# A change to a kernel

A Trainium2 kernel in raw Bass. Each change is traced through the code before it is run; then its result is given, and at the end why.

## The inputs

From the reference program:

~~~python
kernel_name = 'mk_early_fusion_d4_tok_img768_r4_f5456f'
~~~

The reference program's inputs, by name, type and shape:

~~~text
x: float32 [16, 1, 256, 256]
txt: float32 [16, 128, 192]
L0_tok_w: float32 [192, 1024]
L0_tok_b: float32 [192]
L0_attn_Wq: float32 [192, 192]
L0_attn_Wk: float32 [192, 192]
L0_attn_Wv: float32 [192, 192]
L0_ffn_router_w: float32 [8, 192]
L0_ffn_Wg: float32 [8, 768, 192]
L0_ffn_Wu: float32 [8, 768, 192]
L0_ffn_Wd: float32 [8, 192, 768]
L1_attn_Wqkv: float32 [576, 192]
L1_attn_Wproj: float32 [192, 192]
L1_attn_bproj: float32 [192]
L1_attn_s_q: float32 []
L1_attn_s_k: float32 []
L1_attn_s_v: float32 []
L1_attn_s_attn: float32 []
L1_attn_s_after: float32 []
L1_ffn_Wr: float32 [16, 192]
L1_ffn_W1: float32 [16, 192, 768]
L1_ffn_b1: float32 [16, 768]
L1_ffn_W2: float32 [16, 768, 192]
L1_ffn_b2: float32 [16, 192]
L2_attn_W_qkv: float32 [192, 576]
L2_attn_W_proj: float32 [192, 192]
L2_attn_b_proj: float32 [192]
L2_attn_gamma: float32 [192]
L2_attn_beta: float32 [192]
L2_attn_random_features: float32 [64, 16]
L2_ffn_weights_in: float32 [21, 192]
L2_ffn_weights_out: float32 [21, 192]
L3_attn_w_qkv: float32 [576, 192]
L3_attn_w_proj: float32 [192, 192]
L3_attn_b_proj: float32 [192]
L3_ffn_phi: float32 [64, 16, 192]
L3_ffn_ln_g: float32 [64, 192]
L3_ffn_ln_b: float32 [64, 192]
L3_ffn_w1: float32 [64, 192, 384]
L3_ffn_b1: float32 [64, 384]
L3_ffn_w2: float32 [64, 384, 192]
L3_ffn_b2: float32 [64, 192]
~~~

## The kernel

This version passes the check below. Parts that the changes do not touch are left out, as marked.

~~~python
from contextlib import ExitStack
import numpy as np
import concourse.bass as bass
from concourse import mybir
F32 = mybir.dt.float32
BF16 = mybir.dt.bfloat16
I32 = mybir.dt.int32
U32 = mybir.dt.uint32
ALU = mybir.AluOpType
ACT = mybir.ActivationFunctionType
AXX = mybir.AxisListType.X
B, N, D = 16, 192, 192
H2 = 96
TILES = 2 * B
T = B * N
LANES = 2
TURNS = B // LANES
HEADS, DH = 12, 16
GROUPS = 3
ROUND = 12582912.0
EPS = 1e-5
def ds(start, size):
    return bass.ds(start, size)
class Core:
    def __init__(self, nc, ctx):
        self.nc, self.ctx, self.sems = nc, ctx, []
        self.h = self.sb("h", [H2, TILES, D])
        self.cent = self.sb("cent", [H2, TILES, D])
# ... lines 29 to 31 left out
    def sb(self, name, shape, dt=F32, ctx=None):
        return (ctx or self.ctx).enter_context(self.nc.sbuf_tensor(name, shape, dt))
    def ps(self, name, shape, ctx, dt=F32):
        return ctx.enter_context(self.nc.psum_tensor(name, shape, dt))
# ... lines 36 to 46 left out
def embed(k, patchesT, tok_wT, tok_b, txt, visits):
    nc, h = k.nc, k.h
    PF, PT = 1024, 64
    FC = PF // 128
# ... lines 51 to 53 left out
        bias = k.sb("tok_bias", [1, D], ctx=ctx)
        zeros = k.sb("tok_zeros", [128, 8 * D], ctx=ctx)
# ... lines 56 to 60 left out
        src = patchesT.rearrange("(c p) t -> p c t", p=128)
# ... lines 62 to 111 left out
def norm_stats(k, name, src=None):
# ... lines 113 to 116 left out
        both, apart, squares, spread, within, var, std, warm = (
            k.sb(f"{name}_{x}", [H2, TILES], ctx=ctx) for x in ("both", "apart", "squares", "spread", "within", "var", "std", "warm"))
# ... lines 119 to 146 left out
def normed_rows(k, out, b):
    for t in range(2):
        at = ds(b * 2 + t, 1)
        last = k.nc.vector.tensor_scalar(out[:, t:t + 1, :], k.h[:, at, :], k.mean[:, at], k.rstd[:, at],
                                         ALU.subtract, ALU.mult)
    return last
def turn(pe, k, out, rows):
    for dh in range(2):
        for th in range(2):
            last = pe.transpose(out[:, dh * N + th * H2:dh * N + th * H2 + H2],
                                rows[:, th, dh * H2:dh * H2 + H2], k.ident[0:H2, 0:H2])
    return last
def split2(x):
    return x.rearrange("p (a n) -> p a n", a=2)
# ... lines 161 to 163 left out
        wq, wk, wv = (k.sb(f"a0_w{x}", [H2, 2, D], ctx=ctx) for x in "qkv")
        def lanes(name, shape, dt=F32):
            return [k.sb(f"a0_{name}{u}", shape, dt, ctx=ctx) for u in range(LANES)]
        rows, xT, qT, kT, v = (lanes(x, [H2, 2, D]) for x in ("rows", "xT", "qT", "kT", "v"))
        prob, probT = (lanes(x, [H2, 2, N]) for x in ("prob", "probT"))
        nmax, psum_, den, rden = (lanes(x, [H2, 2]) for x in ("nmax", "psum", "den", "rden"))
        bank = [[k.ps(f"a0_bank{u}{j}", [128, 512], ctx) for j in range(4)] for u in range(LANES)]
        S = {x: k.sem(f"a0_{x}") for x in (
            "w_in", "rows", "turned", "xT", "qkv", "qT", "kT", "v", "scores", "nmax", "prob", "probs_turned",
            "probT", "out", "den", "rden", "added")}
# ... lines 174 to 241 left out
                    nc.vector.tensor_copy(kT[u][:], view(u, 2)).then_inc(S["kT"], 1)
# ... lines 243 to 248 left out
                    nc.vector.tensor_scalar(den[u][:], psum_[u][:], float(D) ** 0.5, None, ALU.mult).then_inc(S["den"], 1)
# ... lines 250 to 260 left out
FC = FF // 128
# ... lines 262 to 270 left out
        rows = [k.sb(f"{name}_rows{u}", [H2, 2, D], ctx=ctx) for u in range(SCORE_LANES)]
        xT = [k.sb(f"{name}_xT{u}", [H2, 2, D], ctx=ctx) for u in range(SCORE_LANES)]
        pT = [k.ps(f"{name}_pT{u}", [128, 512], ctx) for u in range(SCORE_LANES)]
        pL = [p[0:H2, 2 * D:2 * D + 2 * E] for p in pT]
        w_in, rowed, turned, copied, kept, scored, logged, added = (
            k.sem(f"{name}_{x}") for x in ("w_in", "rowed", "turned", "copied", "kept", "scored", "logged", "row_added"))
# ... lines 277 to 341 left out
        gap, e, den, rden = (small(x) for x in ("gap", "e", "den", "rden"))
# ... lines 343 to 348 left out
        before = k.ps(f"{name}_before", [128, 512], ctx)
        total = k.ps(f"{name}_total", [128, 512], ctx)
        step, counted, to_exp, exped, masked, summed = (
            k.sem(f"{name}_{x}") for x in ("step", "counted", "to_exp", "exped", "masked", "summed"))
# ... lines 353 to 453 left out
def add_expert_biases(k, name, gate, b2, E, on_gpsimd=None):
    nc, h = k.nc, k.h
    with ExitStack() as ctx:
        w = k.sb(f"{name}_b2", [E, D], ctx=ctx)
        rows = [k.sb(f"{name}_g{u}", [H2, 2, E], ctx=ctx) for u in range(ML)]
# ... lines 459 to 461 left out
        w_in, rowed, turned, copied, summed = (k.sem(f"{name}_g{x}") for x in ("w_in", "rowed", "turned", "copied", "summed"))
# ... lines 463 to 515 left out
def experts(k, name, visits, answers, expert_of, E, w_in1, w_in2, w_down, b1):
# ... lines 517 to 520 left out
    with ExitStack() as ctx:
# ... lines 522 to 525 left out
        bias = None if gated else two("b1_", [128, FC])
        rows, xT = two("vrows", [128, RC, D]), two("vxT", [H2, 2, ROWS])
# ... lines 528 to 532 left out
        loaded = [k.sem(f"{name}_loaded{r}") for r in range(2)]
# ... lines 534 to 536 left out
        turned, copied, lifted, gates, hidden, lowered, outed = (
            k.sem(f"{name}_v{x}") for x in ("turned", "copied", "lifted", "gates", "hidden", "lowered", "outed"))
# ... lines 539 to 575 left out
            def step(i, ahead):
                for r in range(2):
                    n = i * 2 + r
                    pe.wait_ge(loaded[r], (i + 1) * 32)
                    pe.wait_ge(copied, n + 1)
                    for j in range(FC):
                        pe.wait_ge(hidden, (n + 2) * FC + j + 1)
                        for a, w in enumerate((w1, w2) if gated else (w1,)):
                            for d in range(2):
                                last = pe.matmul(pg[j % 3][:, a * ROWS:(a + 1) * ROWS], w[r][:, d, j * 128:(j + 1) * 128],
                                                 xT[r][:, d, :], start=(d == 0), stop=(d == 1))
                        last.then_inc(lifted, 1)
                if ahead:
                    for r in range(2):
                        turn_rows(i + 1, r)
                for r in range(2):
                    n = i * 2 + r
                    pe.wait_ge(down_loaded[r], i * 16 + 16)
                    pe.wait_ge(hidden, (n + 3) * FC + 3)
                    pe.wait_ge(outed, n + 1)
                    for c in range(RC):
                        for j in range(FC):
                            last = pe.matmul(po[r][:, c * D:c * D + D], hid[r][:, j, c * 128:c * 128 + 128],
                                             wd[r][:, j, :], start=(j == 0), stop=(j == FC - 1))
                    last.then_inc(lowered, 1)
# ... lines 601 to 604 left out
        def _(act):
# ... lines 606 to 609 left out
            def step(i, ahead):
                for r in range(2):
                    n = i * 2 + r
                    for j in range(FC):
                        act.wait_ge(lifted, (n + 2) * FC + j + 1)
                        if gated:
                            act.wait_ge(hidden, (n + 2) * FC + j + 2)
                            nc.scalar.activation(silu[j % 2][:], pg[j % 3][:, 0:ROWS], ACT.Silu).then_inc(gates, 1)
                        else:
                            nc.scalar.activation(hid[r][:, j, :], pg[j % 3][:, 0:ROWS], ACT.Gelu,
                                                 bias=bias[r][:, j:j + 1]).then_inc(hidden, 1)
                if ahead:
                    keep_turned(i + 1)
                for r in range(2):
                    act.wait_ge(outed, 2 + i * 2 + r + 1)
                    act.dma_start(answers[ds((i * 2 + r) * ROWS, ROWS), :].rearrange("(c p) d -> p c d", p=128),
                                  out[r][:]).then_inc(stored[r], 16)
# ... lines 627 to 648 left out
def collect(k, name, answers, wts, place_of, parts=4):
    nc, h = k.nc, k.h
    with ExitStack() as ctx:
        got = [k.sb(f"{name}_got{r}", [H2, TILES, D], ctx=ctx) for r in range(2)]
        come = [k.sem(f"{name}_come{p}") for p in range(parts)]
        scaled, added = k.sem(f"{name}_scaled"), k.sem(f"{name}_added")
# ... lines 655 to 691 left out
PAD = GROUPS * 128
VA = DH + 1
def thirds(bank):
    return bank[:].rearrange("p b (a n) -> p (b a) n", n=256)[:, 0:GROUPS, 0:N]
def times_turned(pe, out, turned_rows, w):
    for t in range(2):
        for d in range(2):
            last = pe.matmul(out[:, t, :], turned_rows[:, d, t * H2:t * H2 + H2], w[:, d, :],
                             start=(d == 0), stop=(d == 1))
    return last
def attention1(k, wqk_src, wv_src, wproj_src, bias_src, steps_src):
# ... lines 703 to 705 left out
    with ExitStack() as ctx:
        def one(name, shape, dt=F32):
            return k.sb(f"a1_{name}", shape, dt, ctx=ctx)
        def ring(n, name, shape, dt=F32):
            return [one(f"{name}{r}", shape, dt) for r in range(n)]
        wqk, wv, wp, bias = one("wqk", [H2, 2, 2 * PAD]), one("wv", [H2, 2, D]), one("wp", [128, GROUPS, D]), one("bias", [H2, D])
        s = one("s", [128, 5])
        inv, fac = one("inv", [128, 5]), one("fac", [128, 4])
        rows, xT = one("rows", [H2, 2, D]), one("xT", [H2, 2, D])
# ... lines 715 to 717 left out
        at_s, at_c, at = ring(A_RING, "at_s", [H2, 2 * N]), ring(L_RING, "at_c", [H2, 2 * N]), ring(L_RING, "at", [H2, 2 * N], BF16)
# ... lines 719 to 723 left out
        S = {x: k.sem(f"a1_{x}") for x in (
            "loaded", "cleared", "consts", "biased", "rows", "turned", "xT", "v_in", "v_scaled", "v_clipped", "v",
            "qk_in", "qk_scaled", "qk_clipped", "qk", "scores", "at_scaled", "at_clipped", "at", "weighed",
            "o_scaled", "o_clipped", "o", "projected", "added")}
        block = ctx.enter_context(nc.Block())
        both = split2(turns[0:H2, 0:2 * D])
        def all_steps(engine, step):
            step(0, 0, True, False, True)
            with engine.Fori(0, (B - 4) // 2) as i:
                step(i * 2 + 1, 1, True, True, True)
                step(i * 2 + 2, 0, True, True, True)
            step(B - 3, 1, True, True, True)
            step(B - 2, 0, True, True, True)
            step(B - 1, 1, True, True, False)
            step(B, 0, False, True, False)
# ... lines 739 to 757 left out
        def _(pe):
# ... lines 759 to 772 left out
            def step(n, u, front, back, ahead):
                if front:
                    pe.wait_ge(S["qk"], n + 1)
                for hd in range(HEADS):
# ... lines 777 to 782 left out
                    if ahead and hd == 0:
                        pe.wait_ge(S["rows"], n + 2)
                        if back:
                            pe.wait_ge(S["added"], n)
                        pe.wait_ge(S["v_scaled"], n + 1)
                        turn(pe, k, turns[0:H2], rows).then_inc(S["turned"], 1)
                    if ahead and 2 <= hd < 2 + 2 * GROUPS:
# ... lines 790 to 792 left out
                        if hd == 1 + 2 * GROUPS:
                            last.then_inc(S["qk_in"], 1)
                            times_turned(pe, both, xT, wv).then_inc(S["v_in"], 1)
                    if front and hd in (7, 11):
                        pe.wait_ge(S["at"], n * HEADS + hd - 3)
                        if back and hd == 7:
                            pe.wait_ge(S["o_scaled"], n)
# ... lines 800 to 806 stand in the diff
                        for t in range(2):
                            for g in range(GROUPS):
                                last = pe.matmul(both[:, t, :], o[:, g, t * H2:t * H2 + H2], wp[:, g, :],
                                                 start=(g == 0), stop=(g == GROUPS - 1))
                        last.then_inc(S["projected"], 1)
                if front:
                    pe.wait_ge(S["at"], n * HEADS + HEADS)
                    weigh(u, GROUPS - 1)
            pe.wait_ge(S["loaded"], 80)
            pe.wait_ge(S["rows"], 1)
            turn(pe, k, turns[0:H2], rows).then_inc(S["turned"], 1)
# ... lines 818 to 822 left out
            times_turned(pe, both, xT, wv).then_inc(S["v_in"], 1)
            all_steps(pe, step)
        @block.scalar
        def _(act):
            def keep_x(n):
                act.wait_ge(S["turned"], n + 1)
                nc.scalar.activation(xT[:], both, ACT.Copy).then_inc(S["xT"], 1)
# ... lines 830 to 837 left out
            def step(n, u, front, back, ahead):
                for hd in range(HEADS):
                    if front:
                        act.wait_ge(S["scores"], n * HEADS + hd + 1)
                        act.wait_ge(S["at_clipped"], n * HEADS + hd + 1)
                        nc.scalar.activation(at_s[hd % A_RING][:], s_bank[0:H2, hd % S_RING, 0:2 * N], ACT.Relu,
                                             scale=fac[0:H2, 1:2]).then_inc(S["at_scaled"], 1)
                    if ahead and hd == 0:
                        keep_x(n + 1)
                    if back and hd == 2:
                        act.wait_ge(S["weighed"], 2 + n * GROUPS)
                        nc.scalar.activation(o_s[:], thirds(o_bank), ACT.Identity, scale=fac[:, 3:4]).then_inc(S["o_scaled"], 1)
                    if ahead and hd == 8:
                        scale_qk(n + 1)
                        scale_v(n + 1)
# ... lines 853 to 858 left out
        def _(dve):
# ... lines 860 to 863 left out
            def clip_qk(n):
                dve.wait_ge(S["qk_scaled"], n + 1)
                clipped(qk_c[:], qk_s[:]).then_inc(S["qk_clipped"], 1)
# ... lines 867 to 869 left out
            def round_v(n, u):
                dve.wait_ge(S["v_clipped"], n + 1)
                rounded(v[u][:, :, :, 0:DH], v_c[:].rearrange("p t (h e) -> p t h e", h=HEADS)).then_inc(S["v"], 1)
            def round_qk(n, u):
# ... lines 874 to 878 left out
                last.then_inc(S["qk"], 1)
            def unshift(n, u, hd):
                dve.wait_ge(S["at_clipped"], A_RING + n * HEADS + hd + 1)
                r = (HEADS * u + hd) % L_RING
                nc.vector.tensor_scalar(at[r][:], at_c[r][:], ROUND, None, ALU.subtract).then_inc(S["at"], 1)
# ... lines 884 to 889 stand in the diff
                        dve.wait_ge(S["at_scaled"], S_RING + n * HEADS + hd + 1)
                        nc.vector.tensor_scalar(at_c[(HEADS * u + hd) % L_RING][:], at_s[hd % A_RING][:], TOP, ROUND,
# ... lines 892 to 894 left out
                    if back and hd == 4:
                        dve.wait_ge(S["o_scaled"], n)
                        clipped(o_c[:], o_s[:]).then_inc(S["o_clipped"], 1)
                    if ahead and hd == 6 and (not isinstance(n, int) or n < B - 2):
                        dve.wait_ge(S["turned"], n + 2)
                        normed_rows(k, rows, n + 2).then_inc(S["rows"], 1)
                    if back and hd == 5:
# ... lines 902 to 909 stand in the diff
                if ahead:
                    clip_v(n + 1)
                if back:
                    dve.wait_ge(S["projected"], n)
                    dve.wait_ge(S["biased"], n)
                    hb = h[:, ds(n * 2 - 2, 2), :]
                    nc.vector.scalar_tensor_tensor(out=hb, in0=both, scalar=s[0:H2, 4:5], in1=hb,
                                                   op0=ALU.mult, op1=ALU.add).then_inc(S["added"], 1)
                if ahead:
                    round_v(n + 1, w)
            dve.wait_ge(S["loaded"], 80)
            for c, (of, ahead) in enumerate((("weighed", 2), ("at_scaled", S_RING), ("at_clipped", A_RING), ("added", 1))):
                nc.vector.memset(o_c[:, 0, c:c + 1], 0.0).then_inc(S[of], ahead)
            nc.vector.reciprocal(inv[:], s[:]).then_inc(S["consts"], 1)
            dve.wait_ge(S["consts"], 1)
            nc.vector.tensor_scalar(fac[:, 0:1], s[:, 0:1], s[:, 1:2], DH ** -0.5 / N, ALU.mult, ALU.mult)
# ... lines 926 to 929 left out
            normed_rows(k, rows, 0).then_inc(S["rows"], 1)
# ... lines 931 to 936 left out
def attention3(k, wqk_src, wv_src, wproj_src):
# ... lines 938 to 940 left out
    with ExitStack() as ctx:
        wqk = k.sb("a3_wqk", [H2, 2, 2 * PAD], ctx=ctx)
        wv = k.sb("a3_wv", [H2, 2, D], ctx=ctx)
        wp = k.sb("a3_wp", [128, GROUPS, D], ctx=ctx)
        def two(name, shape):
            return [k.sb(f"a3_{name}{u}", shape, ctx=ctx) for u in range(2)]
        rows, xT = two("rows", [H2, 2, D]), two("xT", [H2, 2, D])
# ... lines 948 to 954 left out
        raw, rden, oT = (k.sb(f"a3_{x}", [128, GROUPS, N], ctx=ctx) for x in ("raw", "rden", "oT"))
# ... lines 956 to 959 left out
        S = {x: k.sem(f"a3_{x}") for x in (
            "loaded", "cleared", "preset", "rows", "turned", "xT", "q_in", "k_in", "v_in", "q", "k", "v", "scores", "low",
            "low_turned", "q_low", "scoresT", "prob", "out", "raw", "spread", "rden", "oT", "projected", "added")}
        block = ctx.enter_context(nc.Block())
        both = split2(turns[0:H2, 0:2 * D])
        def all_steps(engine, step):
            step(0, 0, True, False, False, True)
            step(1, 1, True, True, False, True)
            with engine.Fori(0, (B - 4) // 2) as i:
                step(i * 2 + 2, 0, True, True, True, True)
                step(i * 2 + 3, 1, True, True, True, True)
            step(B - 2, 0, True, True, True, True)
            step(B - 1, 1, True, True, True, False)
            step(B, 0, False, True, True, False)
            step(B + 1, 1, False, False, True, False)
# ... lines 975 to 1081 left out
        def _(act):
# ... lines 1083 to 1085 left out
            def keep_kv(n, u):
                act.wait_ge(S["k_in"], n + 1)
                for j in range(4):
                    at = slice(32 * j, 32 * j + 32)
                    nc.scalar.activation(k_head[u][at, 3 * j:3 * j + 3, :], thirds(t_bank)[at], ACT.Identity,
                                         bias=seventeenth[at, :]).then_inc(S["k"], 1)
# ... lines 1092 to 1095 left out
            def step(n, u, front, back, late, ahead):
                w = 1 - u
                for hd in range(HEADS):
                    if back:
                        act.wait_ge(S["scoresT"], (n - 1) * HEADS + hd + 1)
                        nc.scalar.activation(probT[hd % P_RING][:], t_bank[0:H2, hd % T_RING, 0:2 * N], ACT.Exp,
                                             scale=SCALE).then_inc(S["prob"], 1)
                    if ahead and hd == 6:
                        keep_x(n + 1, w)
                if back:
                    act.wait_ge(S["out"], n)
                    nc.scalar.activation(raw[:], thirds(o_bank), ACT.Copy).then_inc(S["raw"], 1)
                if ahead:
                    keep_kv(n + 1, w)
# ... lines 1110 to 1115 left out
        def _(dve):
# ... lines 1117 to 1119 left out
            def step(n, u, front, back, late, ahead):
                w = 1 - u
                if ahead:
                    normed_rows(k, rows[w], n + 1).then_inc(S["rows"], 1)
                for hd in range(HEADS):
                    if front:
                        dve.wait_ge(S["scores"], n * HEADS + hd + 1)
                        nc.vector.tensor_reduce(low[:, :, hd % 3 * 4 + hd // 3, DH], split2(s_bank[0:H2, hd % S_RING, 0:2 * N]),
                                                AXX, ALU.max, negate=True).then_inc(S["low"], 1)
                    if late and hd == 5:
                        dve.wait_ge(S["projected"], n - 1)
                        hb = h[:, ds(n * 2 - 4, 2), :]
                        nc.vector.tensor_tensor(hb, both, hb, ALU.add).then_inc(S["added"], 1)
                if front:
                    dve.wait_ge(S["low_turned"], n + 1)
                    nc.vector.tensor_tensor(q_low[:], q[:], s_bank[:, :, 0:N], ALU.add).then_inc(S["q_low"], 1)
                if ahead:
                    keep_q(n + 1)
                if back:
                    dve.wait_ge(S["spread"], n)
                    nc.vector.reciprocal(rden[:], thirds(o_bank)).then_inc(S["rden"], 1)
                    dve.wait_ge(S["rden"], n)
                    nc.vector.tensor_tensor(oT[:], raw[:], rden[:], ALU.mult).then_inc(S["oT"], 1)
            nc.vector.tensor_reduce(seventeenth[:], k.ident[:, DH:128:32], AXX, ALU.add).then_inc(S["preset"], 1)
            nc.vector.tensor_copy(pick[:].rearrange("p (j e) -> p j e", e=32),
                                  k.ident[:, DH:128:32].unsqueeze(2).broadcast_to([128, 4, 32])).then_inc(S["preset"], 1)
            dve.wait_ge(S["preset"], 4)
            normed_rows(k, rows[0], 0).then_inc(S["rows"], 1)
            keep_q(0)
            all_steps(dve, step)
# ... lines 1150 to 1302 stand in the diff
        gamma = k.sb("gamma", [H2, D], ctx=ctx)
        beta = k.sb("beta", [H2, D], ctx=ctx)
        scaled = k.sb("an_scaled", [H2, TILES, D], ctx=ctx)
        loaded, scaled_, moved, grown = (k.sem(f"an_{x}") for x in ("loaded", "scaled_up", "moved", "grown"))
# ... lines 1307 to 1309 left out
        def _(sp):
            sp.dma_start(gamma[:], gamma_src.broadcast_to([H2, D])).then_inc(loaded, 16)
            sp.dma_start(beta[:], beta_src.broadcast_to([H2, D])).then_inc(loaded, 16)
        @block.gpsimd
        def _(pool):
            pool.wait_ge(loaded, 32)
# ... lines 1316 to 1339 left out
def walk_tree(k, logits, coeff):
    nc = k.nc
    LAST = NODES - 1
    with ExitStack() as ctx:
# ... lines 1344 to 1347 left out
        step, gelued = k.sem("tree_step"), k.sem("tree_gelued")
# ... lines 1349 to 1353 left out
        def _(dve):
# ... lines 1355 to 1364 left out
            first, level = 0, 0
            while first <= LAST:
# ... lines 1367 to 1383 left out
                first, level = 2 * first + 1, level + 1
# ... lines 1385 to 1403 left out
RING = 4
XA = D + 1
def slots_prepare(k, phiT, xnT, phi, token_low):
    nc = k.nc
    EPS_PHI = 1e-6
    with ExitStack() as ctx:
        sq = k.sb("sp_sq", [H2, 2, SLOTS], ctx=ctx)
        norm, root, scale = (k.sb(f"sp_{x}", [H2, 2, PER], ctx=ctx) for x in ("norm", "root", "scale"))
        rows = [k.sb(f"sp_rows{u}", [H2, 2, D], ctx=ctx) for u in range(LANES)]
        xT = [k.sb(f"sp_xT{u}", [H2, 2, D], ctx=ctx) for u in range(LANES)]
        low = [k.sb(f"sp_low{u}", [H2, 2], ctx=ctx) for u in range(LANES)]
        bank = [k.ps(f"sp_bank{u}", [128, 4, 512], ctx) for u in range(LANES)]
        S = {x: k.sem(f"sp_{x}") for x in ("loaded", "squared", "normed", "step", "rooted", "scaled", "ones", "rows",
                                          "turned", "xT", "kept", "logits", "low", "spread", "spread_kept")}
# ... lines 1418 to 1466 left out
            nc.vector.tensor_reduce(scale[:], sq[:].rearrange("c a (n p) -> c a p n", p=PER), AXX, ALU.add).then_inc(S["step"], 1)
# ... lines 1468 to 1488 left out
def slots_ffn(k, a):
    nc, h, cent = k.nc, k.h, k.cent
    with ExitStack() as ctx:
# ... lines 1492 to 1495 left out
        def lanes(name, shape, n=SL):
            return [k.sb(f"s_{name}{u}", shape, ctx=ctx) for u in range(n)]
# ... lines 1498 to 1508 left out
        xT = lanes("xT", [H2, 2, N])
# ... lines 1510 to 1516 left out
        rows = [y[0:H2, :, 0:D] for y in ys]
        bank = [k.ps(f"s_bank{u}", [128, 2, 512], ctx) for u in range(SL)]
        S = {x: k.sem(f"s_{x}") for x in (
            "small", "ones", "cleared", "quarter", "xT", "rows", "logits", "slot_low", "c_shifted", "dispT", "disp_turned",
            "disp", "slots", "step", "aggr", "var", "rstd", "normed", "normed_turned", "rowsT",
            "affine", "lifted", "hid", "lowered", "outT", "yT", "comb", "y_turned", "ys", "summed",
            "added", "finish")}
        loaded = [k.sem(f"s_loaded{r}") for r in range(RING)]
        block = ctx.enter_context(nc.Block())
        def pair(u, j, rows=128, n=N):
# ... lines 1527 to 1548 left out
                        nc.gpsimd.tensor_copy(xT[u][:], xnT[:, :, ds((i * SL + u) * N, N)]).then_inc(S["xT"], 1)
# ... lines 1550 to 1633 left out
        def _(act):
            act.wait_ge(S["small"], 64)
            act.wait_ge(S["ones"], SL)
            with act.Fori(0, QUARTERS) as q:
                nc.scalar.activation(warm[:], half[:, 0:1], ACT.Exp)
                with act.Fori(0, B // SL) as i:
                    for u in range(SL):
                        n = q * B + i * SL + u
                        act.wait_ge(S["c_shifted"], n + 1)
                        for c in range(QC):
                            last = nc.scalar.activation(dispT[u][:, c, :], pair(u, 0)[:, c, :], ACT.Exp,
                                                        bias=slot_low[u][:, c:c + 1], accum_out=ssum[u][:, c:c + 1])
# ... lines 1646 to 1757 left out
                        nc.vector.tensor_tensor(total[:, at], total[:, at], got[:, :, D], ALU.add).then_inc(S["added"], 1)
# ... lines 1759 to 1772 left out
def build(nc, a, out, stages=99, inject=None):
    with ExitStack() as ctx:
        k = Core(nc, ctx)
        rows = tiles_of(16) * ROWS
        visits = nc.dram_tensor("visits", (rows, D), F32, kind="Internal").ap()
        steps = [
# ... lines 1779 to 1782 left out
            lambda: moe(k, "f0", 8, visits, a["L0_ffn_router_wT"], a["L0_ffn_WgT"], a["L0_ffn_WuT"], a["L0_ffn_WdT"], None, None),
            lambda: norm_stats(k, "n2"),
            lambda: attention1(k, a["L1_attn_WqkT"], a["L1_attn_WvT"], a["L1_attn_WprojT"], a["L1_attn_bproj"], a["L1_attn_steps"]),
# ... lines 1786 to 1792 stand in the diff
            lambda: tree_ffn(k, a["L2_ffn_weights_inT"], a["L2_ffn_weights_out"]),
            lambda: norm_stats(k, "n7"),
            lambda: attention3(k, a["L3_attn_WqkT"], a["L3_attn_WvT"], a["L3_attn_WprojT"]),
# ... lines 1796 to 1800 left out
        for step in steps[:stages]:
# ... lines 1802 to 1810 left out
def layout(x):
# ... lines 1812 to 1828 left out
    def padded(w):
        z = np.zeros((2 * HEADS, 32, D), w.dtype)
        z[:, 0:DH] = w.reshape(2 * HEADS, DH, D)
        return z.reshape(2 * PAD, D).T
    for at, qkv, proj in (("L1_attn", "Wqkv", "Wproj"), ("L3_attn", "w_qkv", "w_proj")):
        w = x[f"{at}_{qkv}"]
        a[f"{at}_WqkT"] = padded(w[0:2 * D].reshape(2, 4, GROUPS, DH, D).transpose(0, 2, 1, 3, 4).reshape(2 * D, D))
        a[f"{at}_WvT"] = w[2 * D:].T
        w = np.zeros((HEADS, 32, D), x[f"{at}_{proj}"].dtype)
        w[:, 0:DH] = x[f"{at}_{proj}"].T.reshape(HEADS, DH, D)
        if at == "L3_attn":
            w[0, DH] = x["L3_attn_b_proj"]
        a[f"{at}_WprojT"] = w.reshape(HEADS * 32, D)
    a["L1_attn_bproj"] = x["L1_attn_bproj"].reshape(1, D)
    a["L2_attn_Wqkv"], a["L2_attn_Wproj"] = x["L2_attn_W_qkv"], x["L2_attn_W_proj"]
# ... lines 1844 to 1854 stand in the diff
    for n in ("w1", "w2"):
        a[n] = x[f"L3_ffn_{n}"]
    for n, c in (("ln_g", H2), ("ln_b", H2), ("b1", 128), ("b2", H2)):
        w = x[f"L3_ffn_{n}"]
        a[n] = w.reshape(EXPERTS3, -1, c).transpose(2, 1, 0)
    a["L1_attn_steps"] = np.stack([x[f"L1_attn_{n}"] for n in ("s_q", "s_k", "s_v", "s_attn", "s_after")]).reshape(1, 5)
    return {n: np.ascontiguousarray(v) for n, v in a.items()}
def kernel(**inputs):
# ... lines 1863 to 1866 left out
    aps = {n: nc.dram_tensor(f"in_{n}", v.shape, mybir.dt.from_np(v.dtype), kind="ExternalInput").ap()
# ... lines 1868 to 1872 left out
~~~

## The check

Each version is built for the chip and then run in the instruction-level simulator with its race detector on. The run must end, and the outputs must be finite and agree with the reference within bounds. A version can fail by a data race, a semaphore race, a deadlock, NaN or inf, wrong values, a read of memory that it has not written, or a refusal by the build. The simulator fills memory that was never written with NaN and refuses most reads of bytes that still belong to an earlier tile.

## Change 1, to the kernel above

~~~diff
--- before.py
+++ after.py
@@ -800,7 +800,7 @@
                         if hd == 7:
                             pe.wait_ge(S["v"], n + 1)
                         weigh(u, (hd - 7) // 4)
-                    if back and hd == 9:
+                    if back and hd == 10:
                         pe.wait_ge(S["o"], n)
                         if ahead:
                             pe.wait_ge(S["v_scaled"], n + 2)
@@ -884,6 +884,8 @@
             def step(n, u, front, back, ahead):
                 w = 1 - u
                 for hd in range(HEADS):
+                    if ahead and hd == 9:
+                        clip_qk(n + 1)
                     if front:
                         if hd % 4 == 0:
                             dve.wait_ge(S["weighed"], n * GROUPS + hd // 4 + 1)
@@ -902,8 +904,6 @@
                         dve.wait_ge(S["o_clipped"], n)
                         rounded(o[:], o_c[:]).then_inc(S["o"], 1)
                     if ahead and hd == 9:
-                        clip_qk(n + 1)
-                    if ahead and hd == 10:
                         round_qk(n + 1, w)
                 if front:
                     unshift(n, u, HEADS - 1)
@@ -1150,153 +1150,178 @@
 FEATURES = 64
 HALF_HEADS = HEADS // 2
 PAIRS = HEADS // 2
-def attention2(k, wqkv_src, feat_src, wproj_src, bias_src):
+def attention2(k, wqkv_src, feat_src, halves_src, wproj_src, bias_src):
     nc, cent = k.nc, k.cent
     EPS_N = 1e-6 * FEATURES
     with ExitStack() as ctx:
-        w = k.sb("a2_w", [H2, 2, 3 * D], ctx=ctx)
-        wp = k.sb("a2_wp", [H2, 2, D], ctx=ctx)
-        bias = k.sb("a2_bias", [H2, D], ctx=ctx)
-        feat = k.sb("a2_feat", [H2, HALF_HEADS * FEATURES], ctx=ctx)
-        less = k.sb("a2_less", [H2, HALF_HEADS * FEATURES], ctx=ctx)
-        def lanes(name, shape, dt=F32):
-            return [k.sb(f"a2_{name}{u}", shape, dt, ctx=ctx) for u in range(LANES)]
-        rows, xT, qT, kT, q2, k2 = (lanes(x, [H2, 2, D]) for x in ("rows", "xT", "qT", "kT", "q2", "k2"))
-        v = lanes("v", [H2, 2, HEADS, VA])
-        qp = lanes("qp", [128, PAIRS, N])
-        kp = lanes("kp", [H2, 2, HEADS * FEATURES])
-        kv = lanes("kv", [128, PAIRS, 2 * VA])
-        den, rden = lanes("den", [H2, 2, HEADS]), lanes("rden", [H2, 2, HEADS])
-        o, oT, y = lanes("o", [H2, 2, D]), lanes("oT", [H2, 2, D]), lanes("y", [H2, 2, D])
-        bank = [k.ps(f"a2_bank{u}", [128, 4, 512], ctx) for u in range(LANES)]
+        def one(name, shape):
+            return k.sb(f"a2_{name}", shape, ctx=ctx)
+        w, wp, bias = one("w", [H2, 2, 3 * D]), one("wp", [H2, 2, D]), one("bias", [H2, D])
+        feat, minus_half = one("feat", [128, HALF_HEADS * FEATURES]), one("minus_half", [H2, 32])
+        rows, xT, v = one("rows", [H2, 2, D]), one("xT", [H2, 2, D]), one("v", [H2, 2, HEADS, VA])
+        qk, squares = one("qk", [128, 2, 2, N]), one("squares", [H2, 2, 2, N])
+        qp, kp = one("qp", [128, PAIRS, N]), one("kp", [H2, 2, HEADS * FEATURES])
+        kv = one("kv", [128, PAIRS, 2 * VA])
+        den, rden = one("den", [H2, 2, HEADS]), one("rden", [H2, 2, HEADS])
+        o, oT = one("o", [H2, 2, D]), one("oT", [H2, 2, D])
+        front = k.ps("a2_front", [128, 6, 512], ctx)
+        back = k.ps("a2_back", [128, 2, 512], ctx)
         S = {x: k.sem(f"a2_{x}") for x in (
-            "loaded", "preset", "rows", "turned", "xT", "qkv", "copied", "q_feat", "qp", "k_feat", "kp", "kv_sums",
-            "kv", "out", "den", "rden", "o", "o_turned", "oT", "projected", "y")}
+            "loaded", "preset", "rows", "based", "turned", "xT", "qkv", "squares", "v", "lengths", "lengths_kept",
+            "q_feat", "qp", "k_feat", "kp", "kv_sums", "kv", "out", "den", "rden", "o", "o_turned", "oT", "projected", "added")}
         block = ctx.enter_context(nc.Block())
-        def both(u, j):
-            return split2(bank[u][0:H2, j, 0:2 * D])
-        def sums(u):
-            return bank[u][0:H2, 1, 0:2 * HEADS * VA].rearrange("p (t h e) -> p t h e", t=2, h=HEADS)
+        def both(bank, j):
+            return split2(bank[0:H2, j, 0:2 * D])
+        sums = back[0:H2, 1, 0:2 * HEADS * VA].rearrange("p (t h e) -> p t h e", t=2, h=HEADS)
+        def all_steps(engine, step):
+            step(0, True, False, True)
+            with engine.Fori(0, B - 2) as i:
+                step(i + 1, True, True, True)
+            step(B - 1, True, True, False)
+            step(B, False, True, False)
         @block.sync
         def _(sp):
             sp.dma_start(w[:], halves(wqkv_src)).then_inc(S["loaded"], 16)
             sp.dma_start(wp[:], halves(wproj_src)).then_inc(S["loaded"], 16)
             sp.dma_start(bias[:], bias_src.broadcast_to([H2, D])).then_inc(S["loaded"], 16)
-            sp.dma_start(feat[:], feat_src[0]).then_inc(S["loaded"], 16)
-            sp.dma_start(less[:], feat_src[1]).then_inc(S["loaded"], 16)
+            sp.dma_start(feat[:], feat_src).then_inc(S["loaded"], 16)
+            sp.dma_start(minus_half[:], halves_src).then_inc(S["loaded"], 16)
         @block.gpsimd
         def _(pool):
-            for u in range(LANES):
-                nc.gpsimd.memset(v[u][:], 1.0).then_inc(S["preset"], 1)
-                nc.gpsimd.memset(kv[u][:], 0.0).then_inc(S["preset"], 1)
+            nc.gpsimd.memset(v[:], 1.0).then_inc(S["preset"], 1)
+            nc.gpsimd.memset(kv[:], 0.0).then_inc(S["preset"], 1)
+            pool.wait_ge(S["loaded"], 80)
+            with pool.Fori(0, B) as n:
+                pool.wait_ge(S["rows"], n + 1)
+                nc.gpsimd.tensor_tensor(cent[:, ds(n * 2, 2), :], rows[:], bias[:].unsqueeze(1).broadcast_to([H2, 2, D]),
+                                        ALU.add).then_inc(S["based"], 1)
         @block.tensor
         def _(pe):
-            pe.wait_ge(S["loaded"], 80)
-            with pe.Fori(0, TURNS) as i:
-                for u in range(LANES):
-                    pe.wait_ge(S["rows"], i * LANES + u + 1)
-                    turn(pe, k, bank[u][0:H2, 0, :], rows[u]).then_inc(S["turned"], 1)
-                for u in range(LANES):
-                    pe.wait_ge(S["xT"], i * LANES + u + 1)
+            def step(n, first, second, ahead):
+                pe.wait_ge(S["kp"], n + 1)
+                if first:
+                    pe.wait_ge(S["rows"], n + 1)
+                    turn(pe, k, front[0:H2, 3, :], rows).then_inc(S["turned"], 1)
+                if second:
+                    pe.wait_ge(S["v"], n)
+                    for pair in range(PAIRS):
+                        for m in range(2):
+                            last = pe.matmul(back[:, 0, pair * 2 * VA:(pair + 1) * 2 * VA],
+                                             kp[:, m, pair * 128:pair * 128 + 128],
+                                             v[:, m, 2 * pair:2 * pair + 2, :].rearrange("p h e -> p (h e)"),
+                                             start=(m == 0), stop=(m == 1))
+                    last.then_inc(S["kv_sums"], 1)
+                if first:
+                    pe.wait_ge(S["xT"], n + 1)
                     for j in range(2):
                         for e in range(2):
                             for d in range(2):
                                 c = j * D + e * H2
-                                pe.matmul(both(u, j)[:, e, :], w[:, d, c:c + H2], xT[u][:, d, :],
+                                pe.matmul(both(front, j)[:, e, :], w[:, d, c:c + H2], xT[:, d, :],
                                           start=(d == 0), stop=(d == 1))
-                    times_turned(pe, both(u, 2), xT[u], w[:, :, 2 * D:3 * D]).then_inc(S["qkv"], 1)
-                for u in range(LANES):
-                    pe.wait_ge(S["copied"], i * LANES + u + 1)
-                    for pair in range(PAIRS):
-                        e, c = pair // 3, pair % 3 * 128
-                        out = bank[u][:, pair // 2, pair % 2 * N:pair % 2 * N + N]
-                        pe.matmul(out, feat[:, c:c + 128], qT[u][:, e, :], start=True, stop=False)
-                        last = pe.matmul(out, less[:, c:c + 128], q2[u][:, e, :], start=False, stop=True)
-                    last.then_inc(S["q_feat"], 1)
-                for u in range(LANES):
-                    pe.wait_ge(S["qp"], i * LANES + u + 1)
-                    for t in range(2):
-                        for e in range(2):
-                            out = bank[u][0:H2, 2 * t + e, 0:384]
-                            pe.matmul(out, kT[u][:, e, t * H2:t * H2 + H2], feat[:], start=True, stop=False)
-                            last = pe.matmul(out, k2[u][:, e, t * H2:t * H2 + H2], less[:], start=False, stop=True)
-                    last.then_inc(S["k_feat"], 1)
-                for u in range(LANES):
-                    pe.wait_ge(S["kp"], i * LANES + u + 1)
-                    for pair in range(PAIRS):
-                        for m in range(2):
-                            last = pe.matmul(bank[u][:, 0, pair * 2 * VA:(pair + 1) * 2 * VA],
-                                             kp[u][:, m, pair * 128:pair * 128 + 128],
-                                             v[u][:, m, 2 * pair:2 * pair + 2, :].rearrange("p h e -> p (h e)"),
-                                             start=(m == 0), stop=(m == 1))
-                    last.then_inc(S["kv_sums"], 1)
-                for u in range(LANES):
-                    pe.wait_ge(S["kv"], i * LANES + u + 1)
+                    times_turned(pe, both(front, 2), xT, w[:, :, 2 * D:3 * D]).then_inc(S["qkv"], 1)
+                if second:
+                    pe.wait_ge(S["kv"], n)
+                    pe.wait_ge(S["added"], n)
                     for t in range(2):
                         for pair in range(PAIRS):
                             c = (t * PAIRS + pair) * 2 * VA
-                            last = pe.matmul(bank[u][0:H2, 1, c:c + 2 * VA], qp[u][:, pair, t * H2:t * H2 + H2],
-                                             kv[u][:, pair, :], start=True, stop=True)
+                            last = pe.matmul(back[0:H2, 1, c:c + 2 * VA], qp[:, pair, t * H2:t * H2 + H2],
+                                             kv[:, pair, :], start=True, stop=True)
                     last.then_inc(S["out"], 1)
-                for u in range(LANES):
-                    pe.wait_ge(S["o"], i * LANES + u + 1)
-                    turn(pe, k, bank[u][0:H2, 2, :], o[u]).then_inc(S["o_turned"], 1)
-                for u in range(LANES):
-                    pe.wait_ge(S["oT"], i * LANES + u + 1)
-                    times_turned(pe, both(u, 3), oT[u], wp).then_inc(S["projected"], 1)
+                if first:
+                    pe.wait_ge(S["squares"], n + 1)
+                    for j in range(2):
+                        for e in range(2):
+                            last = pe.matmul(front[H2:128, 4 + j, e * N:e * N + N], minus_half[:], squares[:, j, e, :],
+                                             start=True, stop=True)
+                    last.then_inc(S["lengths"], 1)
+                if second:
+                    pe.wait_ge(S["o"], n)
+                    turn(pe, k, back[0:H2, 0, :], o).then_inc(S["o_turned"], 1)
+                if first:
+                    pe.wait_ge(S["lengths_kept"], n + 1)
+                    for pair in range(PAIRS):
+                        last = pe.matmul(front[:, 3 + pair // 2, pair % 2 * N:pair % 2 * N + N],
+                                         feat[:, pair % 3 * 128:pair % 3 * 128 + 128], qk[:, 0, pair // 3, :],
+                                         start=True, stop=True)
+                    last.then_inc(S["q_feat"], 1)
+                    pe.wait_ge(S["v"], n + 1)
+                    for t in range(2):
+                        for e in range(2):
+                            if 2 * t + e == 3:
+                                pe.wait_ge(S["qp"], n + 1)
+                            last = pe.matmul(front[0:H2, 2 * t + e, 0:384], qk[:, 1, e, t * H2:t * H2 + H2], feat[:],
+                                             start=True, stop=True)
+                    last.then_inc(S["k_feat"], 1)
+                if second:
+                    pe.wait_ge(S["oT"], n)
+                    times_turned(pe, both(back, 1), oT, wp).then_inc(S["projected"], 1)
+            pe.wait_ge(S["loaded"], 80)
+            all_steps(pe, step)
         @block.scalar
         def _(act):
-            act.wait_ge(S["preset"], 2 * LANES)
-            with act.Fori(0, TURNS) as i:
-                for u in range(LANES):
-                    act.wait_ge(S["turned"], i * LANES + u + 1)
-                    nc.scalar.activation(xT[u][:], both(u, 0), ACT.Copy).then_inc(S["xT"], 1)
-                for u in range(LANES):
-                    act.wait_ge(S["qkv"], i * LANES + u + 1)
-                    nc.scalar.activation(qT[u][:], both(u, 0), ACT.Copy)
-                    nc.scalar.activation(kT[u][:], both(u, 1), ACT.Copy)
-                    nc.scalar.activation(q2[u][:], both(u, 0), ACT.Square)
-                    nc.scalar.activation(k2[u][:], both(u, 1), ACT.Square)
-                    nc.scalar.activation(v[u][:, :, :, 0:DH], both(u, 2).rearrange("p t (h e) -> p t h e", h=HEADS),
-                                         ACT.Copy).then_inc(S["copied"], 1)
-                for u in range(LANES):
-                    act.wait_ge(S["q_feat"], i * LANES + u + 1)
-                    nc.scalar.activation(qp[u][:].rearrange("p (b a) n -> p b (a n)", a=2),
-                                         bank[u][:, 0:3, 0:2 * N], ACT.Exp).then_inc(S["qp"], 1)
-                for u in range(LANES):
-                    act.wait_ge(S["k_feat"], i * LANES + u + 1)
-                    nc.scalar.activation(kp[u][:].rearrange("p t (e n) -> p (t e) n", e=2),
-                                         bank[u][0:H2, :, 0:384], ACT.Exp).then_inc(S["kp"], 1)
-                for u in range(LANES):
-                    act.wait_ge(S["o_turned"], i * LANES + u + 1)
-                    nc.scalar.activation(oT[u][:], both(u, 2), ACT.Copy).then_inc(S["oT"], 1)
+            def step(n, first, second, ahead):
+                if first:
+                    act.wait_ge(S["turned"], n + 1)
+                    nc.scalar.activation(xT[:], both(front, 3), ACT.Copy).then_inc(S["xT"], 1)
+                    act.wait_ge(S["qkv"], n + 1)
+                    q_and_k = front[0:H2, 0:2, 0:2 * D]
+                    nc.scalar.activation(squares[:].rearrange("p j e n -> p j (e n)"), q_and_k, ACT.Square)
+                    nc.scalar.activation(qk[0:H2].rearrange("p j e n -> p j (e n)"), q_and_k, ACT.Copy).then_inc(S["squares"], 1)
+                if second:
+                    act.wait_ge(S["o_turned"], n)
+                    nc.scalar.activation(oT[:], both(back, 0), ACT.Copy).then_inc(S["oT"], 1)
+                if first:
+                    act.wait_ge(S["q_feat"], n + 1)
+                    nc.scalar.activation(qp[:].rearrange("p (b a) n -> p b (a n)", a=2),
+                                         front[:, 3:6, 0:2 * N], ACT.Exp).then_inc(S["qp"], 1)
+                    act.wait_ge(S["k_feat"], n + 1)
+                    nc.scalar.activation(kp[:].rearrange("p t (e n) -> p (t e) n", e=2),
+                                         front[0:H2, 0:4, 0:384], ACT.Exp).then_inc(S["kp"], 1)
+            act.wait_ge(S["preset"], 4)
+            nc.scalar.activation(rden[:, 0, :], den[:, 0, :], ACT.Exp).then_inc(S["rden"], 1)
+            all_steps(act, step)
         @block.vector
         def _(dve):
-            dve.wait_ge(S["preset"], 2 * LANES)
-            with dve.Fori(0, TURNS) as i:
-                for u in range(LANES):
-                    normed_rows(k, rows[u], i * LANES + u).then_inc(S["rows"], 1)
-                for u in range(LANES):
-                    dve.wait_ge(S["kv_sums"], i * LANES + u + 1)
-                    src = bank[u][:, 0, 0:PAIRS * 2 * VA].rearrange("p (a e) -> p a e", a=PAIRS)
-                    nc.vector.tensor_copy(kv[u][0:64, :, 0:VA], src[0:64, :, 0:VA])
-                    nc.vector.tensor_copy(kv[u][64:128, :, VA:2 * VA], src[64:128, :, VA:2 * VA]).then_inc(S["kv"], 1)
-                for u in range(LANES):
-                    dve.wait_ge(S["out"], i * LANES + u + 1)
-                    nc.vector.tensor_scalar(den[u][:], sums(u)[:, :, :, DH], EPS_N, None, ALU.add).then_inc(S["den"], 1)
-                    dve.wait_ge(S["den"], i * LANES + u + 1)
-                    nc.vector.reciprocal(rden[u][:], den[u][:]).then_inc(S["rden"], 1)
-                    dve.wait_ge(S["rden"], i * LANES + u + 1)
-                    nc.vector.tensor_tensor(o[u][:].rearrange("p t (h e) -> p t h e", h=HEADS),
-                                            sums(u)[:, :, :, 0:DH],
-                                            rden[u][:].unsqueeze(3).broadcast_to([H2, 2, HEADS, DH]),
+            def step(n, first, second, ahead):
+                if second:
+                    dve.wait_ge(S["kv_sums"], n)
+                    src = back[:, 0, 0:PAIRS * 2 * VA].rearrange("p (a e) -> p a e", a=PAIRS)
+                    nc.vector.tensor_copy(kv[0:64, :, 0:VA], src[0:64, :, 0:VA])
+                    nc.vector.tensor_copy(kv[64:128, :, VA:2 * VA], src[64:128, :, VA:2 * VA]).then_inc(S["kv"], 1)
+                if first:
+                    dve.wait_ge(S["qkv"], n + 1)
+                    nc.vector.tensor_copy(v[:, :, :, 0:DH], both(front, 2).rearrange("p t (h e) -> p t h e", h=HEADS)
+                                          ).then_inc(S["v"], 1)
+                if second:
+                    dve.wait_ge(S["out"], n)
+                    nc.vector.tensor_scalar(den[:], sums[:, :, :, DH], EPS_N, None, ALU.add).then_inc(S["den"], 1)
+                    dve.wait_ge(S["den"], n)
+                    nc.vector.reciprocal(rden[:], den[:]).then_inc(S["rden"], 1)
+                    dve.wait_ge(S["rden"], n + 1)
+                    nc.vector.tensor_tensor(o[:].rearrange("p t (h e) -> p t h e", h=HEADS), sums[:, :, :, 0:DH],
+                                            rden[:].unsqueeze(3).broadcast_to([H2, 2, HEADS, DH]),
                                             ALU.mult).then_inc(S["o"], 1)
-                for u in range(LANES):
-                    dve.wait_ge(S["projected"], i * LANES + u + 1)
-                    nc.vector.tensor_tensor(y[u][:], both(u, 3), rows[u][:], ALU.add).then_inc(S["y"], 1)
-                    dve.wait_ge(S["y"], i * LANES + u + 1)
-                    nc.vector.tensor_tensor(cent[:, ds((i * LANES + u) * 2, 2), :], y[u][:],
-                                            bias[:].unsqueeze(1).broadcast_to([H2, 2, D]), ALU.add)
+                if first:
+                    dve.wait_ge(S["lengths"], n + 1)
+                    nc.vector.tensor_copy(qk[H2:128].rearrange("p j e n -> p j (e n)"), front[H2:128, 4:6, 0:2 * N]
+                                          ).then_inc(S["lengths_kept"], 1)
+                if ahead:
+                    dve.wait_ge(S["based"], n + 1)
+                    normed_rows(k, rows, n + 1).then_inc(S["rows"], 1)
+                if second:
+                    dve.wait_ge(S["projected"], n)
+                    at = cent[:, ds(n * 2 - 2, 2), :]
+                    nc.vector.tensor_tensor(at, at, both(back, 1), ALU.add).then_inc(S["added"], 1)
+            nc.vector.memset(den[:], 0.0).then_inc(S["preset"], 1)
+            nc.vector.memset(rden[:], 0.0).then_inc(S["preset"], 1)
+            dve.wait_ge(S["preset"], 4)
+            nc.vector.memset(o[:, 0, 0:1], 0.0).then_inc(S["kp"], 1)
+            nc.vector.memset(o[:, 0, 1:2], 0.0).then_inc(S["added"], 1)
+            normed_rows(k, rows, 0).then_inc(S["rows"], 1)
+            dve.wait_ge(S["rden"], 1)
+            all_steps(dve, step)
 def add_normed(k, gamma_src, beta_src, parts=4):
     nc, h, cent = k.nc, k.h, k.cent
     with ExitStack() as ctx:
@@ -1786,7 +1811,7 @@
             lambda: norm_stats(k, "n3"),
             lambda: moe(k, "f1", 16, visits, a["L1_ffn_WrT"], a["L1_ffn_W1"], None, a["L1_ffn_W2"], a["L1_ffn_b1"], a["L1_ffn_b2"]),
             lambda: norm_stats(k, "n4"),
-            lambda: attention2(k, a["L2_attn_Wqkv"], a["L2_attn_features"], a["L2_attn_Wproj"], a["L2_attn_b_proj"]),
+            lambda: attention2(k, a["L2_attn_Wqkv"], a["L2_attn_features"], a["L2_attn_minus_half"], a["L2_attn_Wproj"], a["L2_attn_b_proj"]),
             lambda: norm_stats(k, "n5", src=k.cent),
             lambda: add_normed(k, a["L2_attn_gamma"], a["L2_attn_beta"]),
             lambda: norm_stats(k, "n6"),
@@ -1844,11 +1869,14 @@
     for n in ("b_proj", "gamma", "beta"):
         a[f"L2_attn_{n}"] = x[f"L2_attn_{n}"].reshape(1, D)
     f = x["L2_attn_random_features"]
-    blocks = np.zeros((2, HALF_HEADS, DH, HALF_HEADS, FEATURES), f.dtype)
+    blocks = np.zeros((128, HALF_HEADS, FEATURES), f.dtype)
+    minus_half = np.zeros((HALF_HEADS, DH, 32), f.dtype)
     for n in range(HALF_HEADS):
-        blocks[0, n, :, n, :] = f.T
-        blocks[1, n, :, n, :] = -0.5
-    a["L2_attn_features"] = blocks.reshape(2, H2, HALF_HEADS * FEATURES)
+        blocks[n * DH:(n + 1) * DH, n] = f.T
+        blocks[H2 + n, n] = 1.0
+        minus_half[n, :, n] = -0.5
+    a["L2_attn_features"] = blocks.reshape(128, HALF_HEADS * FEATURES)
+    a["L2_attn_minus_half"] = minus_half.reshape(H2, 32)
     a["L2_ffn_weights_inT"] = x["L2_ffn_weights_in"].T
     a["L2_ffn_weights_out"] = x["L2_ffn_weights_out"]
     a["phiT"] = x["L3_ffn_phi"].transpose(2, 0, 1).reshape(D, SLOTS)
~~~

### Trace

1. Hunks in order.
- attention1, PE: the projection into `both` (bank `turns`) moves from hd 9 to hd 10; semaphores `o`, `v_scaled`, `projected`.
- attention1, DVE: `clip_qk(n + 1)` moves to the head of hd 9, and `round_qk(n + 1, w)` moves from hd 10 to the tail of hd 9; `qk_scaled`, `qk_clipped`, `qk`.
- attention2 is rewritten. It has single buffers instead of lanes, PSUM `front` (6 banks) and `back` (2 banks), a stacked `qk` [128,2,2,192], `squares`, `minus_half`, and a pipeline of 17 steps. GpSimd now writes `cent`, and DVE adds to it in place. New semaphores are `based`, `squares`, `v`, `lengths`, `lengths_kept`, `added`.
- build: one more argument. layout: `L2_attn_features` becomes [128,384], and `L2_attn_minus_half` [96,32] is new.

2. attention1, PE. Can the projection at hd 10 block? It waits `S["o"] >= n` (DVE at hd 5) and `v_scaled >= n + 2`, which ACT gives at hd 8. ACT at hd 8 needs scores of head 8 and `v_in` from PE at hd 7, both before PE hd 10. The consumer `dve.wait_ge(S["projected"], n)` stands after DVE's whole head loop. This closes.

3. attention1, DVE. `clip_qk(n + 1)` waits `qk_scaled >= n + 2`. ACT reaches that after `at_scaled` of head 8, whose wait `at_clipped >= n*12 + 9` includes the A_RING credit, so it does not need DVE's clip of head 9. PE gives `qk_in` at hd 7 after `at >= n*12 + 4`, from an unshift of an early head. No cycle appears. `round_qk` has its body left out; it receives `w = 1 - u`, the set other than the one this step's scores use.

4. attention2 operands. `front` is 6 x 2 KiB and `back` 2 x 2 KiB, exactly eight banks. The lengths matmul has lhsT [96,32], rhs [96,192] and output partitions 96..127, a column tile start that the Trainium skill allows (TensorE, "Packing small matmuls"). `qk[H2:128]` starts at 96 in both SBUF and PSUM. GpSimd touches only `cent`, `rows` and `bias`, all SBUF.

5. Values. `minus_half[n, :, n] = -0.5` gives row 96+n minus half the head's squared length, and columns 6..31 give zeros, so rows 102..127 are finite. `blocks[H2 + n, n] = 1.0` adds that row to the 64 features of head n. One K=128 product equals the old two-matmul sum. The q index `pair // 3`, `pair % 3 * 128` matches the old one. This closes.

6. Presets. `preset` gets 2 from GpSimd and 2 from DVE, and both waits ask for all 4. ACT writes Exp(0) to `rden[:, 0, :]` and raises `rden` to 1; DVE waits for 1 before its steps, then step n raises it to n+1 and waits n+1. `kp` gets 1 from DVE; ACT's first increment needs `k_feat`, which needs PE's `kp >= 1`, so the two are ordered. `added` starts at 1 and step n makes it n+1.

7. Step 0: PE passes `kp >= 1`, turns rows into front bank 3, waits `xT >= 1`, and writes banks 0, 1, 2. ACT reads 0 and 1; DVE reads 2. PE waits `squares >= 1`, then writes banks 4 and 5. DVE copies them and raises `lengths_kept`. PE writes q features into 3, 4, 5, waits `v >= 1`, writes k features to 0, 1, 2, and waits `qp >= 1` before bank 3. Every bank is read out before rewriting.

8. Step 1: `kp >= 2` means turn 0's `kp` is complete. Could DVE overwrite `v` before kv_sums has read it? DVE waits `kv_sums >= 1` and then `qkv >= 2`. Could back bank 1 be overwritten under DVE? PE waits `added >= 1` here, and in step 2 `added >= 2`, which is step 1's add. Back bank 0: kv sums are read under `kv`, then `o` is turned there, and ACT's read is closed by `oT` before the next kv_sums.

9. Deadlock. Order in a middle step: PE turn, kv_sums, qkv, out, lengths, o_turned, q_feat, k_feat, projected. DVE: kv, v, den, rden, o, lengths_kept, rows, added. ACT: xT, squares, oT, qp, kp. Each wait names something earlier in this order. Step 16 needs `kp >= 17`, which is 1 + 16. No cycle.

10. `rows` is now single. PE's turn of n precedes `lengths`, which DVE awaits before `normed_rows(k, rows, n + 1)`. GpSimd's read is closed by `dve.wait_ge(S["based"], n + 1)`, inside `if ahead:`.

11. `cent`. GpSimd, trip n, writes `cent[:, ds(n * 2, 2), :]` and raises `based` to n+1. DVE step n reads and writes `cent[:, ds(n * 2 - 2, 2), :]`, turn n-1, so it needs `based >= n`. Is that always waited for?
- Step 1 touches turn 0; step 0 waited `based >= 1`. Closed.
- Step 8 touches turn 7; step 7 waited `based >= 8`. Closed.
- Step 15 touches turn 14; step 14, `ahead` true, waited `based >= 15`. Closed.
- Step 16 touches turn 15 and needs `based >= 16`. Step 15 is `step(B - 1, True, True, False)` and step 16 is `step(B, False, True, False)`, so neither runs the `based` wait. The last value awaited is 15.

12. Is there another path from GpSimd's trip 15? The pool increments only `preset` and `based`. PE and ACT never wait on `based`, and in step 16 `dve.wait_ge(S["projected"], n)` carries nothing of GpSimd's beyond the `based >= 15` that DVE itself awaited. Trip 15 starts from `rows >= 16`, raised by DVE in step 14; that orders its start, not its end. Its write of `cent[:, 30:32, :]` therefore has no order with `nc.vector.tensor_tensor(at, at, both(back, 1), ALU.add)` in step 16. The engines are independent and synchronise only through semaphores (the Trainium skill, "Trainium Architecture"). The end of the block comes after both accesses.

13. Remaining places: the new `a["L2_attn_minus_half"]` is set in layout; `loaded` reaches 5 x 16 = 80 and PE and GpSimd await it before using weights or bias. `v[..., DH]` and the off-diagonal of `kv` come from the memsets. Nothing else opens.

14. Weighing. The attention1 moves, values, banks and counts hold. The missing wait on `based` for turn 15 is present on every schedule. In time GpSimd will very probably have finished a full step earlier, so the numbers would likely be right, but no semaphore orders the two accesses to `cent[:, 30:32, :]`. The race detector is expected to report a data race there in step B.

Verdict before the run: it fails with a data race (chance of passing: 10 in 100).

### Result

The version failed with a data race.

~~~text
RaceCondition: Single-core race (core 0)
READ(cent) without proper synchronization with prior op WRITE(cent) which is Pool instruction #342, but this READ is only synchronized with Pool instructions through #341.
Prior Instruction I-6218 :  PL TensorTensor out=[dt.float32@cent_set:R[Pool_tmp_6225][[6144, 96], [1, 384]]] in=[dt.float32@a2_rows_set:[[384, 96], [1, 384]], dt.float32@a2_bias_set:[[192, 96], [0, 2], [1, 192]]] op=AluOpType.add  update:S[a2_based]++1
Current Instruction I-6623 : DVE TensorTensor wait:S[a2_projected]>=16 out=[dt.float32@cent_set+5760:[[6144, 96], [1, 384]]] in=[dt.float32@cent_set+5760:[[6144, 96], [1, 384]], dt.float32@a2_back_set+512:[[1024, 96], [1, 384]]] op=AluOpType.add  update:S[a2_added]++1
~~~

## Trying a fix

Step 11 found it. The READ is I-6623 at cent_set+5760 = 30 * 192, turn 15, after a2_projected>=16; the WRITE is Pool #342, I-6218, whose `based` increment goes unawaited. Each `second` step needs `based >= n` beside its add, as attention1 does with `biased`.

~~~diff
--- before.py
+++ after.py
@@ -1313,4 +1313,5 @@
                 if second:
                     dve.wait_ge(S["projected"], n)
+                    dve.wait_ge(S["based"], n)
                     at = cent[:, ds(n * 2 - 2, 2), :]
                     nc.vector.tensor_tensor(at, at, both(back, 1), ALU.add).then_inc(S["added"], 1)
~~~

Step 16 now awaits `based >= 16`, the last of GpSimd's sixteen increments, so the write of turn 15 precedes the add. Trip 15 needs only `rows >= 16`, given in step 14, so no deadlock opens. In earlier steps the count was already awaited, and a surplus increment follows the counted ones on GpSimd. The main risk is wrong values, since the race may have stopped the run before the output comparison. Chance of passing: 92 in 100.

The patched version passed the check.

The pass confirms the cure: the patch closes the one open step and keeps the whole change. With values compared and passed, the forecast's worry about them is settled in the simulator, and the version was not run on a chip. Only step 16 needed the wait, not each `second` step as the try says: elsewhere it orders nothing new, since each earlier `second` step follows a step that had already awaited its count. It gives up only DVE's freedom to add before GpSimd's trip 15 ends. The printed lines show no other place to mend.

## Why change 1 failed

The rule that decides the case is in the Trainium skill, "Trainium Architecture", and the message agrees: engines run in parallel and synchronise only through semaphores. Before the change DVE alone wrote `cent` in attention2, from `rows`, `y` and `bias`, so no other engine's write had to be awaited.

A chip is exposed too. If Pool's write were late, DVE would read old `cent` and one of the two writes would be lost. Pool has about two steps of slack, so wrong values may be rare; not run.

The trace in hindsight. The verdict before the run was right, by the reported cause; steps 11 and 12 decided it, and their counts hold.

Step 3 is false in "PE gives `qk_in` at hd 7 after `at >= n*12 + 4`": at hd 7 the `qk_in` increment is issued before that wait, which stands in the later `if front and hd in (7, 11)`. Step 4 is false in "GpSimd touches only `cent`, `rows` and `bias`": it also runs `memset` on `v` and `kv`, both SBUF. Neither changes the finding.

Steps 2 and 3 lean on left-out bodies of `scale_v`, `scale_qk` and `round_qk`. The patched version keeps both attention1 moves, so the check accepts them together with the rest. Step 14's guess about timing remains not run.

To carry over. When an accumulator's base write moves to another engine in a pipelined loop, check the drain steps: a wait guarded by `ahead` for buffer reuse does not cover the last turn's read of what that engine wrote.
